# A change to a kernel

A Trainium2 kernel in raw Bass. Each change is traced through the code before it is run; then its result is given, and at the end why.

## The inputs

From the reference program:

~~~python
kernel_name = 'mk_gnn_resnorm_d2_gnn_r8_3d297f'
~~~

The reference program's inputs, by name, type and shape:

~~~text
x: float32 [6250, 256]
src: int32 [100000]
dst: int32 [100000]
L0_gnn_Wq: float32 [256, 256]
L0_gnn_Wk: float32 [256, 256]
L0_gnn_Wv: float32 [256, 256]
L0_gnn_ln_g: float32 [256]
L0_gnn_ln_b: float32 [256]
L0_gnn_W1: float32 [256, 1024]
L0_gnn_b1: float32 [1024]
L0_gnn_prelu_alpha: float32 [1024]
L0_gnn_W2: float32 [1024, 256]
L0_gnn_b2: float32 [256]
L1_gnn_W: float32 [256, 256]
L1_gnn_b: float32 [256]
~~~

## The kernel

This version passes the check below. Parts that the changes do not touch are left out, as marked.

~~~python
from contextlib import ExitStack
import concourse.bass as bass
from concourse import mybir
ALU = mybir.AluOpType
ACT = mybir.ActivationFunctionType
AX = mybir.AxisListType
F32 = mybir.dt.float32
BF16 = mybir.dt.bfloat16
I32 = mybir.dt.int32
P = 128
N_NODES, F, HEADS = 6250, 256, 8
DH = F // HEADS
N_EDGES = 100000
HID = 4 * F
HC = HID // P
FC = F // P
BIG = 1.0e30
EPS = 1e-5
WINS = -(-N_NODES // P)
WINS_PAD = WINS + 1
NODES_PAD = WINS_PAD * P
NO_NODE = WINS * P
TILES = -(-N_EDGES // P)
TROWS = 112
TPR = -(-TILES // TROWS)
TILES_PAD = TROWS * TPR
GS = 4
RING = 4
LAP = GS * RING
assert LAP * HEADS == P
SLOTS = -(-(TILES + WINS - 1) // (2 * LAP)) * 2 * LAP
SLOTS_TAB = -(-SLOTS // P) * P
SC = SLOTS_TAB // P
LAPS = SLOTS // LAP
AW = F + HEADS + 1
RW = F + AW
ENDS = 2 * LAP + 1
assert SLOTS % (2 * LAP) == 0 and SLOTS_TAB >= SLOTS + LAP and TILES_PAD >= TILES
def wait(eng, sem, value):
    if not isinstance(value, int) or value > 0:
        eng.wait_ge(sem, value)
def laps(eng, body, count):
    body(0, False)
    with eng.Fori(1, count - 1) as i:
        body(i, False)
    body(count - 1, True)
class Shared:
    def __init__(self, nc, life):
        self.nc, self.life = nc, life
    def sb(self, name, shape, dt, life):
        return life.enter_context(self.nc.sbuf_tensor(name, shape, dt))
    def ps(self, name, shape, dt, life):
        return life.enter_context(self.nc.psum_tensor(name, shape, dt))
    def sem(self, name):
        return self.life.enter_context(self.nc.semaphore(name))
def build(nc, x, xT, edges, wqkv, ln_g, ln_b, w1, b1, alpha, w2, b2, wT, bl, out):
    with ExitStack() as top:
# ... lines 58 to 60 left out
        e.kv_rows = nc.dram_tensor("kv_rows", (NODES_PAD, 2 * F), F32).ap()
        e.x1_rows = nc.dram_tensor("x1_rows", (WINS * P, F), F32).ap()
        e.cut_rows = nc.dram_tensor("cut_rows", (SLOTS_TAB, P + 1), F32).ap()
        e.src_idx = e.sb("src_idx", [P, SLOTS_TAB], I32, top)
        e.neg_loc = e.sb("neg_loc", [P, SLOTS_TAB], F32, top)
        e.win_at = e.sb("win_at", [P, SLOTS_TAB], I32, top)
        e.iota_f = e.sb("iota_f", [P, P], F32, top)
        e.ident_f = e.sb("ident_f", [P, P], F32, top)
        e.ident_b = e.sb("ident_b", [P, P], BF16, top)
        e.eps_col = e.sb("eps_col", [P, 1], F32, top)
        e.stage = e.sb("stage", [P, 2, RING, GS], I32, top)
# ... lines 72 to 87 left out
def build_tables(nc, e):
    with ExitStack() as ctx:
# ... lines 90 to 130 left out
        def _(sp):
            sp.dma_start(ed[:], e.edges.rearrange("(p t) c -> p t c", p=TROWS)).then_inc(ed_in, 16)
            sp.wait_ge(tab_d, 23)
            sp.dma_start(e.cut_rows.rearrange("(c p) r -> p c r", p=P), cut[:]).then_inc(cut_out, 16)
            sp.wait_ge(cut_out, 16)
        @block.gpsimd
        def _(pool):
# ... lines 138 to 145 left out
            pool.iota(e.iota_f[:], [[1, P]], base=0, channel_multiplier=0,
                      allow_small_or_imprecise_dtypes=True).then_inc(consts, 1)
            pool.memset(e.ident_f[:], 0.0).then_inc(consts, 1)
            pool.memset(e.head_eq[:], 1.0).then_inc(consts, 1)
            pool.memset(e.eps_col[:], EPS).then_inc(consts, 1)
# ... lines 151 to 160 left out
            pool.affine_select(e.head_eq[:].rearrange("p (h s) -> p h s", s=LAP),
                               e.head_eq[:].rearrange("p (h s) -> p h s", s=LAP),
                               [[LAP, HEADS], [0, LAP]], ALU.is_ge, 0.0, base=LAP - 1,
                               channel_multiplier=-1).then_inc(consts, 1)
            pool.wait_ge(tab_d, 14)
# ... lines 166 to 170 left out
        def _(dve):
            done = [0]
            def step(ins):
                done[0] += 1
                ins.then_inc(tab_d, 1)
                dve.wait_ge(tab_d, done[0])
# ... lines 177 to 207 left out
            step(dve.tensor_scalar(cut[:, :, 1:P], cut[:, :, 1:P], -BIG, None, ALU.mult))
            step(dve.tensor_tensor(end_diag[:], e.ident_f[:].unsqueeze(1).unsqueeze(1).to_broadcast([P, 2, SC, P]),
                                   key[:, :, P - 1::1 - P].rearrange("p c e -> p e c").unsqueeze(3).to_broadcast(
                                       [P, 2, SC, P]), ALU.mult))
            dve.wait_ge(tab_pe, 4)
            half = SLOTS_TAB // 2
            for n in range(2):
                cols = slice(n * half, (n + 1) * half)
                step(dve.tensor_copy(e.win_at[:, cols], ps_row[:, n, 0:half]))
            for c in range(SC):
                dve.wait_ge(tab_pe, 5 + c)
                step(dve.tensor_copy(e.src_idx[:, c * P:(c + 1) * P], ps_t[:, c % 4, 0, :]))
                step(dve.tensor_scalar(e.neg_loc[:, c * P:(c + 1) * P], ps_t[:, c % 4, 1, :], -1.0, None, ALU.mult))
            step(dve.tensor_copy(e.ident_b[:], e.ident_f[:]))
            step(dve.tensor_reduce(e.slot_sel[:], e.ident_f[:].rearrange("p (h s) -> p s h", s=LAP),
                                   AX.X, ALU.add))
            dve.wait_ge(tab_pe, 5 + SC)
# ... lines 225 to 244 left out
            step(dve.tensor_scalar(e.apart[:], e.apart[:], -BIG, None, ALU.mult))
            step(dve.tensor_scalar(first_win[:], e.win_at[:, 0:SLOTS:LAP], -float(P), -1.0, ALU.mult, ALU.add))
            step(dve.tensor_tensor(e.first_loc[:], end_key[:, 1, 0:SLOTS:LAP], first_win[:], ALU.add))
        @block.tensor
        def _(pe):
# ... lines 250 to 271 left out
            for c in range(SC):
                if c >= 4:
                    pe.wait_ge(tab_d, 26 + 2 * (c - 3))
                pe.transpose(ps_t[:, c % 4, 0, :], src_f[:, c, :], e.ident_f[:])
                pe.transpose(ps_t[:, c % 4, 1, :], loc_f[:, c, :], e.ident_f[:]).then_inc(tab_pe, 1)
            pe.wait_ge(tab_d, 26 + 2 * SC)
            flat = end_diag[:].rearrange("p e c n -> p (e c n)")
# ... lines 279 to 282 left out
QB = 5
QLAPS = WINS_PAD // (2 * QB)
Q_SCALE = float(F) ** -0.5
def project(nc, e):
    assert WINS_PAD % (2 * QB) == 0 and Q_SCALE == 2.0 ** -4
    with ExitStack() as ctx:
        xt = e.sb("xt", [P, 2, FC, QB * P], F32, ctx)
# ... lines 290 to 303 left out
        def _(sp):
            def load(i, b):
                wait(sp, projected, (2 * i + b - 1) * QB)
                sp.dma_start(xt[:, b], xT_v[:, :, bass.ds((2 * i + b) * (QB * P), QB * P)]).then_inc(xt_in[b], 16)
            def store(i, b):
                sp.wait_ge(kv_copied, (2 * i + b + 1) * QB)
                sp.dma_start(kv_v[:, bass.ds((2 * i + b) * QB, QB), :], kv_sb[:, b]).then_inc(kv_stored[b], 16)
            def lap(i, last):
                for b in range(2):
                    store(i, b)
                    if not last:
                        load(i + 1, b)
# ... lines 316 to 341 left out
        def _(act):
            def lap(i, last):
                for b in range(2):
                    wait(act, kv_stored[b], 16 * i)
                    for m in range(QB):
                        done = (2 * i + b) * QB + m
                        par = (b * QB + m) % 2
                        act.wait_ge(projected, done + 1)
                        act.activation(kv_sb[:, b, m, :], ps_kv[:, par, :], ACT.Copy).then_inc(kv_copied, 1)
            laps(act, lap, QLAPS)
        @block.vector
        def _(dve):
            def lap(i, last):
                for t in range(2 * QB):
                    done = 2 * QB * i + t
                    dve.wait_ge(projected, done + 1)
                    dve.tensor_scalar(e.q_all[:, bass.ds(done * F, F)], ps_q[:, t % 2, 0:F], Q_SCALE, None,
                                      ALU.mult).then_inc(q_kept, 1)
            laps(dve, lap, QLAPS)
def edge_laps(eng, turn):
    turn(0, 0, 2)
    turn(0, 1, 2)
    with eng.Fori(1, LAPS // 2 - 1) as i:
        turn(i, 0, 2)
        turn(i, 1, 2)
    turn(LAPS // 2 - 1, 0, 1)
    turn(LAPS // 2 - 1, 1, 0)
def following(i, par, by):
    return (i + (par + by) // 2, (par + by) % 2)
def edge_attention(nc, e):
    with ExitStack() as ctx:
        kv = e.sb("kv", [P, 2, RING, GS, RW], F32, ctx)
        hot_s = e.sb("hot_s", [P, 2, GS, P], BF16, ctx)
        hot_t = e.sb("hot_t", [P, 2, GS, P], F32, ctx)
        hot_m = e.sb("hot_m", [P, 2, GS, P], F32, ctx)
        score = e.sb("score", [P, HEADS, LAP], F32, ctx)
        below = e.sb("below", [P, HEADS, LAP], F32, ctx)
        cut = e.sb("cut_in", [P, 2, P + 1], F32, ctx)
        run = e.sb("run", [P, P], F32, ctx)
        run_b = e.sb("run_b", [P, P], F32, ctx)
        top_m = e.sb("top_m", [P, P], F32, ctx)
        spread = e.sb("spread", [P, ENDS], F32, ctx)
        cand = e.sb("cand", [P, 2, ENDS], F32, ctx)
        end_max = e.sb("end_max", [P, 2], F32, ctx)
        drop = e.sb("drop", [P, 2], F32, ctx)
        node_hot = e.sb("node_hot", [P, P], F32, ctx)
        head_drop = e.sb("head_drop", [P, HEADS], F32, ctx)
        rescale = e.sb("rescale", [P, HEADS], F32, ctx)
        ps_hot = e.ps("ps_hot", [P, 2, GS, P], BF16, ctx)
        ps_lap = e.ps("ps_lap", [P, 512], F32, ctx)
        ps_q = e.ps("ps_q2", [P, 2, 2, F], F32, ctx)
        ps_sum = e.ps("ps_sum", [P, GS, 512], F32, ctx)
        turned_score = ps_lap[:, 0:P]
        turned_m = ps_lap[:, P:2 * P]
        all_ends = ps_lap[:, 2 * P:2 * P + ENDS]
        node_drop = ps_lap[:, 3 * P:3 * P + HEADS]
        staged = e.sem("staged")
        rows_in = [[e.sem(f"rows_in{b}{g}") for g in range(RING)] for b in range(2)]
        pool_turns = e.sem("pool_turns")
        act_turns = e.sem("act_turns")
        cut_in = [e.sem("cut_in0"), e.sem("cut_in1")]
        cleared = e.sem("cleared")
        s_far = e.sem("s_far")
        hot_s_made = e.sem("hot_s_made")
        hot_turned = e.sem("hot_turned")
        hot_t_copied = e.sem("hot_t_copied")
        q_picked = e.sem("q_picked")
        multiplied = e.sem("multiplied")
        scored = e.sem("scored")
        score_turned = e.sem("score_turned")
        spread_made = e.sem("spread_made")
        ends_spread = e.sem("ends_spread")
# ... lines 414 to 417 left out
        m_turned = e.sem("m_turned")
        below_made = e.sem("below_made")
        exps_put = e.sem("exps_put")
        drop_rows_made = e.sem("drop_rows_made")
# ... lines 422 to 428 left out
        block = ctx.enter_context(nc.Block())
        def group_no(i, par, g):
            return (2 * i + par) * RING + g
        @block.sync
        def _(sp):
            def turn(i, par, left):
                wait(sp, m_made, 2 * i + par - 1)
                for h in range(HEADS):
                    sp.dma_start(cut[h * LAP:(h + 1) * LAP, par, :],
                                 e.cut_rows[bass.ds((2 * i + par) * LAP, LAP), :]).then_inc(cut_in[par], 16)
            edge_laps(sp, turn)
        @block.gpsimd
        def _(pool):
            def turn(i, par, left):
                for g in range(RING):
                    n = group_no(i, par, g)
                    pool.wait_ge(staged, n + 1)
                    wait(pool, summed, GS * (n - 2 * RING + 1))
                    pool.sem_inc(pool_turns, 1)
                    for j in range(GS):
                        pool.indirect_dma_start(out=kv[:, par, g, j, 0:2 * F], out_offset=None, in_=e.kv_rows[:, :],
                                                in_offset=bass.IndirectOffsetOnAxis(ap=e.stage[:, par, g, j:j + 1],
                                                                                    axis=0)
                                                ).then_inc(rows_in[par][g], 16)
            edge_laps(pool, turn)
        @block.scalar
        def _(act):
            def stage_lap(i, par):
                for g in range(RING):
                    wait(act, rows_in[par][g], 16 * GS * i)
                    act.sem_inc(act_turns, 1)
                    act.activation(e.stage[:, par, g, :], e.src_idx[:, bass.ds(group_no(i, par, g) * GS, GS)],
                                   ACT.Copy).then_inc(staged, 1)
            def make_hot(i, par, g, hot, far, made, free_sem, free_value):
                n = group_no(i, par, g)
                wait(act, free_sem, free_value)
                act.sem_inc(act_turns, 1)
                for j in range(GS):
                    ins = act.activation(hot[:, g % 2, j, :], e.iota_f[:], ACT.Abs,
                                         bias=e.neg_loc[:, bass.ds(n * GS + j, 1)])
                ins.then_inc(far, 1)
                act.wait_ge(far, n + 1)
                act.activation(hot[:, g % 2], hot[:, g % 2], ACT.Relu, bias=1.0, scale=-1.0).then_inc(made, 1)
            def hot_for_score(i, par, g):
                make_hot(i, par, g, hot_s, s_far, hot_s_made, hot_turned, group_no(i, par, g) - 1)
            def hot_for_sum(i, par, g):
                make_hot(i, par, g, hot_m, m_far, hot_m_made, summed, GS * (group_no(i, par, g) - 1))
            def copy_turned(i, par, g):
                n = group_no(i, par, g)
                act.wait_ge(hot_turned, n + 1)
                wait(act, q_picked, 2 * (n - 1))
                act.activation(hot_t[:, g % 2], ps_hot[:, g % 2], ACT.Copy).then_inc(hot_t_copied, 1)
            def exps(i, par):
                lap = 2 * i + par
                act.wait_ge(dropped, lap + 1)
                act.activation(drop[:, 1:2], drop[:, 0:1], ACT.Exp).then_inc(drop_exp, 1)
                act.wait_ge(below_made, lap + 1)
                act.activation(kv[:, par].rearrange("p g j w -> p (g j) w")[:, :, 2 * F:2 * F + HEADS],
                               below[:].rearrange("p h s -> p s h"), ACT.Exp).then_inc(exps_put, 1)
            def prepare(i, par, g):
                hot_for_score(i, par, g)
                copy_turned(i, par, g)
            def turn(i, par, left):
                for g in range(RING):
                    hot_for_sum(i, par, g)
                    if g < RING - 1:
                        if left:
                            prepare(*following(i, par, 1), g + 1)
                    elif left > 1:
                        prepare(*following(i, par, 2), 0)
                if left > 1:
                    stage_lap(*following(i, par, 2))
                if left:
                    exps(*following(i, par, 1))
            stage_lap(0, 0)
            stage_lap(0, 1)
            for g in range(RING):
                prepare(0, 0, g)
            prepare(0, 1, 0)
            act.wait_ge(cleared, 3)
            exps(0, 0)
            edge_laps(act, turn)
        @block.vector
        def _(dve):
            regs = [dve.alloc_register(f"sum_win{j}") for j in range(GS)]
            lap_reg = dve.alloc_register("lap_win")
            LAP_STEPS = 6
            def score_group(i, par, g):
                n = group_no(i, par, g)
                dve.wait_ge(rows_in[par][g], 16 * GS * (i + 1))
                for half in range(2):
                    dve.wait_ge(q_picked, 2 * n + half + 1)
                    rows = kv[:, par, g, 2 * half:2 * half + 2, 0:F]
                    dve.tensor_tensor(rows, rows, ps_q[:, half], ALU.mult).then_inc(multiplied, 1)
                if g == 0:
                    wait(dve, below_made, 2 * i + par)
                dve.wait_ge(multiplied, 2 * n + 2)
                dve.tensor_reduce(score[:, :, g * GS:(g + 1) * GS].rearrange("p h j -> p j h"),
                                  kv[:, par, g, :, 0:F].rearrange("p j (h d) -> p j h d", d=DH),
                                  AX.X, ALU.add).then_inc(scored, 1)
            def weigh_group(i, par, g):
                if g == 0:
                    dve.wait_ge(exps_put, 2 * i + par + 1)
                rows = kv[:, par, g, :, F:2 * F].rearrange("p j (h d) -> p j h d", d=DH)
                dve.tensor_tensor(rows, rows,
                                  kv[:, par, g, :, 2 * F:2 * F + HEADS].unsqueeze(3).to_broadcast([P, GS, HEADS, DH]),
                                  ALU.mult).then_inc(weighed, 1)
            def add_slots(i, par, g, slots):
                n = group_no(i, par, g)
                for j in slots:
                    if j == 0:
                        dve.reg_load(regs, e.win_at[0:1, bass.ds(n * GS, GS)])
                    win = dve.snap(regs[j], min_val=0, max_val=WINS_PAD - 1)
                    dve.wait_ge(summed, GS * n + j + 1)
                    wait(dve, added, GS * n + j)
                    dst = e.acc[:, bass.ds(win * AW, AW)]
                    dve.tensor_tensor(dst, dst, ps_sum[:, j, 0:AW], ALU.add).then_inc(added, 1)
            def own_ends(i, par):
                lap = 2 * i + par
                dve.wait_ge(cut_in[par], 16 * HEADS * (i + 1))
                dve.wait_ge(score_turned, lap + 1)
                dve.tensor_tensor_scan(run[:], cut[:, par, 0:P], turned_score, -BIG, ALU.add,
                                       ALU.max).then_inc(lap_d, 1)
                dve.tensor_tensor_scan(run_b[:, ::-1], cut[:, par, P:0:-1], turned_score[:, ::-1], -BIG, ALU.add,
                                       ALU.max).then_inc(lap_d, 1)
                dve.wait_ge(lap_d, LAP_STEPS * lap + 2)
                dve.tensor_scalar(spread[:, 0:LAP], e.slot_sel[:], run[:, P - 1:P], None,
                                  ALU.mult).then_inc(lap_d, 1)
                dve.tensor_scalar(spread[:, LAP:2 * LAP], e.slot_sel[:], run_b[:, 0:1], None,
                                  ALU.mult).then_inc(spread_made, 1)
            def maxima(i, par):
                lap = 2 * i + par
                dve.wait_ge(ends_spread, lap + 1)
                dve.tensor_tensor(cand[:], e.apart[:, bass.ds(lap, 1)].rearrange("p l a b -> p (l a) b"),
                                  all_ends.unsqueeze(1).to_broadcast([P, 2, ENDS]), ALU.add).then_inc(lap_d, 1)
                dve.wait_ge(lap_d, LAP_STEPS * lap + 4)
                dve.tensor_reduce(end_max[:], cand[:], AX.X, ALU.max).then_inc(lap_d, 1)
                dve.wait_ge(lap_d, LAP_STEPS * lap + 5)
                dve.tensor_tensor_scan(run[:], cut[:, par, 0:P], turned_score, end_max[:, 0:1], ALU.add,
                                       ALU.max).then_inc(lap_d, 1)
                dve.scalar_tensor_tensor(drop[:, 0:1], all_ends[:, ENDS - 1:ENDS], end_max[:, 0:1],
                                         e.goes_on[:, bass.ds(lap, 1)], ALU.subtract, ALU.mult).then_inc(dropped, 1)
                dve.wait_ge(lap_d, LAP_STEPS * lap + 6)
                dve.tensor_tensor_scan(top_m[:, ::-1], cut[:, par, P:0:-1], run[:, ::-1], end_max[:, 1:2], ALU.add,
                                       ALU.max).then_inc(m_made, 1)
                dve.wait_ge(m_made, lap + 1)
                dve.tensor_tensor(spread[:, ENDS - 1:ENDS], top_m[:, P - 1:P], e.slot_sel[:, LAP - 1:LAP],
                                  ALU.mult).then_inc(rescale_d, 1)
            def take_maxima(i, par):
                lap = 2 * i + par
                dve.wait_ge(m_turned, lap + 1)
                dve.tensor_tensor(below[:].rearrange("p h s -> p (h s)"), score[:].rearrange("p h s -> p (h s)"),
                                  turned_m, ALU.subtract).then_inc(below_made, 1)
                dve.tensor_scalar(node_hot[:], e.iota_f[:], e.first_loc[:, bass.ds(lap, 1)], None,
                                  ALU.is_equal).then_inc(rescale_d, 1)
                dve.wait_ge(drop_exp, lap + 1)
                own = e.ident_f[:, 0:P:LAP]
                dve.scalar_tensor_tensor(head_drop[:], own, drop[:, 1:2], own, ALU.mult,
                                         ALU.subtract).then_inc(drop_rows_made, 1)
            RESCALE_STEPS = 5
            def bring_down(i, par):
                lap = 2 * i + par
                dve.wait_ge(node_dropped, lap + 1)
                dve.reg_load(lap_reg, e.win_at[0:1, bass.ds(lap * LAP, 1)])
                win = dve.snap(lap_reg, min_val=0, max_val=WINS_PAD - 1)
                dve.tensor_scalar(rescale[:], node_drop, 1.0, None, ALU.add).then_inc(rescale_d, 1)
                dve.wait_ge(rescale_d, RESCALE_STEPS * lap + 3)
                wait(dve, added, LAP * lap)
                sums = e.acc[:, bass.ds(win * AW, F)].rearrange("p (h d) -> p h d", d=DH)
                dve.tensor_tensor(sums, sums, rescale[:].unsqueeze(2).to_broadcast([P, HEADS, DH]),
                                  ALU.mult).then_inc(rescale_d, 1)
                exps = e.acc[:, bass.ds(win * AW + F, HEADS)]
                dve.tensor_tensor(exps, exps, rescale[:], ALU.mult).then_inc(rescale_d, 1)
                dve.wait_ge(rescale_d, RESCALE_STEPS * lap + 5)
            def turn(i, par, left):
                nxt = following(i, par, 1)
                bring_down(i, par)
                for g in range(RING):
                    if left:
                        score_group(*nxt, g)
                    weigh_group(i, par, g)
                    if g > 0:
                        add_slots(i, par, g - 1, range(GS))
                if left:
                    own_ends(*nxt)
                add_slots(i, par, RING - 1, range(0, 2))
                if left:
                    maxima(*nxt)
                add_slots(i, par, RING - 1, range(2, GS))
                if left:
                    take_maxima(*nxt)
            dve.memset(e.acc[:], 0.0).then_inc(cleared, 1)
            dve.memset(kv[:, :, :, :, RW - 1:RW], 1.0).then_inc(cleared, 1)
            dve.memset(spread[:], 0.0).then_inc(cleared, 1)
            dve.wait_ge(cleared, 3)
            for g in range(RING):
                score_group(0, 0, g)
            own_ends(0, 0)
            maxima(0, 0)
            take_maxima(0, 0)
            edge_laps(dve, turn)
        @block.tensor
        def _(pe):
            regs = [pe.alloc_register(f"pick_win{j}") for j in range(GS)]
            def turn_hot(i, par, g):
                n = group_no(i, par, g)
                pe.wait_ge(hot_s_made, n + 1)
                wait(pe, hot_t_copied, n - 1)
                for j in range(GS):
                    mm = pe.transpose(ps_hot[:, g % 2, j, :], hot_s[:, g % 2, j, :], e.ident_b[:])
                mm.then_inc(hot_turned, 1)
            def pick_q(i, par, g):
                n = group_no(i, par, g)
                pe.reg_load(regs, e.win_at[0:1, bass.ds(n * GS, GS)])
                pe.wait_ge(hot_t_copied, n + 1)
                for half in range(2):
                    wait(pe, multiplied, 2 * n + half - 1)
                    for j in range(2 * half, 2 * half + 2):
                        win = pe.snap(regs[j], min_val=0, max_val=WINS_PAD - 1)
                        mm = pe.matmul(ps_q[:, half, j % 2, :], hot_t[:, g % 2, j, :],
                                       e.q_all[:, bass.ds(win * F, F)], start=True, stop=True)
                    mm.then_inc(q_picked, 1)
            def sum_group(i, par, g):
                n = group_no(i, par, g)
                pe.wait_ge(hot_m_made, n + 1)
                pe.wait_ge(weighed, n + 1)
                for j in range(GS):
                    wait(pe, added, GS * (n - 1) + j + 1)
                    pe.matmul(ps_sum[:, j, 0:AW], hot_m[:, g % 2, j, :], kv[:, par, g, j, F:RW],
                              start=True, stop=True).then_inc(summed, 1)
            def turn_score(i, par):
                lap = 2 * i + par
                pe.wait_ge(scored, RING * (lap + 1))
                wait(pe, below_made, lap)
                pe.transpose(turned_score, score[:].rearrange("p h s -> p (h s)"), e.ident_f[:]).then_inc(score_turned, 1)
            def spread_ends(i, par):
                pe.wait_ge(spread_made, 2 * i + par + 1)
                pe.matmul(all_ends, e.head_eq[:], spread[:], start=True, stop=True).then_inc(ends_spread, 1)
            def turn_m(i, par):
                lap = 2 * i + par
                pe.wait_ge(m_made, lap + 1)
                pe.transpose(turned_m, top_m[:], e.ident_f[:]).then_inc(m_turned, 1)
            def drop_nodes(i, par):
                pe.wait_ge(drop_rows_made, 2 * i + par + 1)
                pe.matmul(node_drop, node_hot[:], head_drop[:], start=True, stop=True).then_inc(node_dropped, 1)
            def turn(i, par, left):
                nxt = following(i, par, 1)
                for g in range(RING):
                    if left:
                        if g < RING - 1:
                            turn_hot(*nxt, g + 1)
                        if g > 0:
                            pick_q(*nxt, g)
                    sum_group(i, par, g)
                if left:
                    turn_score(*nxt)
                    if left > 1:
                        turn_hot(*following(i, par, 2), 0)
                    spread_ends(*nxt)
                    if left > 1:
                        pick_q(*following(i, par, 2), 0)
                    turn_m(*nxt)
                    drop_nodes(*nxt)
            pe.wait_ge(cleared, 3)
            turn_hot(0, 0, 0)
            for g in range(RING):
                if g < RING - 1:
                    turn_hot(0, 0, g + 1)
                pick_q(0, 0, g)
            turn_score(0, 0)
            turn_hot(0, 1, 0)
            spread_ends(0, 0)
            pick_q(0, 1, 0)
            turn_m(0, 0)
            drop_nodes(0, 0)
            edge_laps(pe, turn)
def edge_mean(nc, e):
    with ExitStack() as ctx:
        r_buf = e.sb("r_buf", [P, RING, GS, F], F32, ctx)
        hot = e.sb("hot", [P, 2, GS, P], F32, ctx)
        ps_sum = e.ps("ps_mean", [P, 2, GS, 512], F32, ctx)
        staged = e.sem("r_staged")
        rows_in = [e.sem(f"r_rows_in{g}") for g in range(RING)]
        pool_turns = e.sem("r_pool_turns")
        act_turns = e.sem("r_act_turns")
        cleared = e.sem("r_cleared")
        far = e.sem("r_far")
# ... lines 716 to 720 left out
        def _(pool):
            def lap(i, last):
                for g in range(RING):
                    n = i * RING + g
                    pool.wait_ge(staged, n + 1)
                    wait(pool, summed, GS * (n - RING + 1))
                    pool.sem_inc(pool_turns, 1)
                    for j in range(GS):
                        pool.indirect_dma_start(out=r_buf[:, g, j, :], out_offset=None, in_=e.x1_rows[:, :],
                                                in_offset=bass.IndirectOffsetOnAxis(ap=e.stage[:, 0, g, j:j + 1],
                                                                                    axis=0)
                                                ).then_inc(rows_in[g], 16)
            laps(pool, lap, LAPS)
        @block.scalar
        def _(act):
            def stage_group(i, g):
                act.activation(e.stage[:, 0, g, :], e.src_idx[:, bass.ds(i * LAP + g * GS, GS)],
                               ACT.Copy).then_inc(staged, 1)
            def lap(i, last):
                for g in range(RING):
                    n = i * RING + g
                    wait(act, summed, GS * (n - 1))
                    act.sem_inc(act_turns, 1)
                    for j in range(GS):
                        ins = act.activation(hot[:, g % 2, j, :], e.iota_f[:], ACT.Abs,
                                             bias=e.neg_loc[:, bass.ds(n * GS + j, 1)])
                    ins.then_inc(far, 1)
                    act.wait_ge(far, n + 1)
                    act.activation(hot[:, g % 2], hot[:, g % 2], ACT.Relu, bias=1.0, scale=-1.0).then_inc(hot_made, 1)
                    if g == 0:
                        wait(act, rows_in[RING - 1], 16 * GS * i)
                        act.sem_inc(act_turns, 1)
                        stage_group(i, RING - 1)
                    elif not last:
                        act.wait_ge(rows_in[g - 1], 16 * GS * (i + 1))
                        act.sem_inc(act_turns, 1)
                        stage_group(i + 1, g - 1)
            for g in range(RING - 1):
# ... lines 759 to 761 left out
        def _(dve):
            regs = [dve.alloc_register(f"mean_win{j}") for j in range(GS)]
            def lap(i, last):
                for g in range(RING):
                    n = i * RING + g
                    dve.reg_load(regs, e.win_at[0:1, bass.ds(n * GS, GS)])
                    for j in range(GS):
                        win = dve.snap(regs[j], min_val=0, max_val=WINS_PAD - 1)
                        dve.wait_ge(summed, GS * n + j + 1)
                        wait(dve, added, GS * n + j)
                        dst = e.acc[:, bass.ds(win * AW, F)]
                        dve.tensor_tensor(dst, dst, ps_sum[:, g % 2, j, 0:F], ALU.add).then_inc(added, 1)
            dve.memset(e.acc[:], 0.0).then_inc(cleared, 1)
# ... lines 775 to 777 left out
        def _(pe):
            def lap(i, last):
                for g in range(RING):
                    n = i * RING + g
                    pe.wait_ge(rows_in[g], 16 * GS * (i + 1))
                    pe.wait_ge(hot_made, n + 1)
                    wait(pe, added, GS * (n - 1))
                    for j in range(GS):
                        pe.matmul(ps_sum[:, g % 2, j, 0:F], hot[:, g % 2, j, :], r_buf[:, g, j, :],
                                  start=True, stop=True).then_inc(summed, 1)
            laps(pe, lap, LAPS)
PAIRS = -(-WINS // 2)
NLAPS = (PAIRS - 1) // 2
assert 2 * NLAPS == PAIRS - 1 and WINS % 2 == 1
def pair_laps(eng, body):
    body(0, 0, 2, 2, 2)
    body(1, 1, 2, 2, 2)
    with eng.Fori(1, NLAPS - 1) as i:
        body(2 * i, 0, 2, 2, 2)
        body(2 * i + 1, 1, 2, 2, 2)
    body(PAIRS - 3, 0, 2, 2, 1)
    body(PAIRS - 2, 1, 2, 1, 0)
    body(PAIRS - 1, 0, 1, 0, 0)
LN_STEPS = 7
def layer_norm(dve, step, dst, src, mv, stats, nw, settled, var_ready, std_ready, count):
    for w in range(nw):
        step(dve.bn_stats(stats[:, w, :], src[:, w, :]), w == nw - 1)
    dve.sem_inc(settled, 1)
    for w in range(nw):
        step(dve.bn_aggr(mv[:, w, 0:2], stats[:, w, :]), w == nw - 1)
    dve.sem_inc(var_ready, 1)
    dve.wait_ge(std_ready, count)
    step(dve.reciprocal(mv[:, 0:nw, 3:4], mv[:, 0:nw, 2:3]))
    for w in range(nw):
        step(dve.tensor_scalar(dst[:, w, :], src[:, w, :], mv[:, w, 0:1], mv[:, w, 3:4],
                               ALU.subtract, ALU.mult), w == nw - 1)
def root(act, mv, nw, eps_col, var_ready, std_ready, count):
    act.wait_ge(var_ready, count)
    act.activation(mv[:, 0:nw, 2:3], mv[:, 0:nw, 1:2], ACT.Sqrt, bias=eps_col).then_inc(std_ready, 1)
def node_ffn(nc, e):
    with ExitStack() as ctx:
# ... lines 819 to 828 left out
        hid = e.sb("hid", [P, HC, 2 * P], F32, ctx)
        zr = e.sb("zr", [P, 2, HEADS], F32, ctx)
        t0 = e.sb("t0", [P, 2, F], F32, ctx)
        mv = e.sb("mv", [P, 2, 4], F32, ctx)
# ... lines 833 to 858 left out
        def _(sp):
            sp.dma_start(w1_sb[:], e.w1.rearrange("(c p) n -> p c n", p=P)).then_inc(par_in, 16)
            sp.dma_start(w2_sb[:], e.w2.rearrange("(c p) n -> p c n", p=P)).then_inc(par_in, 16)
            for k, col in enumerate((e.b1, e.alpha)):
                sp.dma_start(cols[:, k, :], col).then_inc(par_in, 16)
            for k, row in enumerate((e.ln_g, e.ln_b, e.b2)):
                sp.dma_start(rows[:, k, :], row.to_broadcast([P, F])).then_inc(par_in, 16)
            def body(n, par, nw, nxt, nxt2):
                wait(sp, x1_made, n - 1)
                sp.dma_start(x_in[:, par, 0:nw, :], x_v[:, bass.ds(2 * n, nw), :]).then_inc(x_ld[par], 16)
            pair_laps(sp, body)
        @block.gpsimd
        def _(pool):
            def body(n, par, nw, nxt, nxt2):
                pool.wait_ge(x1_made, n + 1)
                pool.dma_start(x1_v[:, bass.ds(2 * n, nw), :], x1_s[:, bass.ds(2 * n, nw), :]).then_inc(x1_out, 16)
            pair_laps(pool, body)
            pool.wait_ge(x1_out, 16 * PAIRS)
        @block.vector
        def _(dve):
            done = [0]
            def pre(n, par, nw, step):
                root_no = 3 * n - 1 if not isinstance(n, int) or n > 0 else 1
                a = e.acc[:, bass.ds(2 * n * AW, nw * AW)].rearrange("p (w a) -> p w a", a=AW)
                h = t0[:, 0:nw]
                step(dve.tensor_scalar(zr[:, 0:nw], a[:, :, F:F + HEADS], 0.5, None, ALU.max))
                step(dve.reciprocal(zr[:, 0:nw], zr[:, 0:nw]))
                step(dve.tensor_tensor(h.rearrange("p w (h d) -> p w h d", d=DH),
                                       a[:, :, 0:F].rearrange("p w (h d) -> p w h d", d=DH),
                                       zr[:, 0:nw].unsqueeze(3).to_broadcast([P, nw, HEADS, DH]), ALU.mult))
                dve.wait_ge(x_ld[par], 8 * (n - par) + 16)
                step(dve.tensor_tensor(h, h, x_in[:, par, 0:nw], ALU.add))
                layer_norm(dve, step, h, h, mv, stats, nw, settled, var_ready, std_ready, root_no)
                step(dve.tensor_tensor(h, h, rows[:, 0:1, :].to_broadcast([P, nw, F]), ALU.mult))
                step(dve.tensor_tensor(rst[:, par, 0:nw], h, rows[:, 1:2, :].to_broadcast([P, nw, F]), ALU.add))
                dve.sem_inc(rst_made, 1)
            def prelu(n, nw):
                wait(dve, ffn_mm, n)
                for hc in range(HC):
                    dve.wait_ge(relu_d, HC * n + hc + 1)
                    dve.scalar_tensor_tensor(hid[:, hc, 0:nw * P], relu_n[:, hc, 0:nw * P], neg[:, 1, hc:hc + 1],
                                             relu_p[:, hc, 0:nw * P], ALU.mult, ALU.add).then_inc(hid_made, 1)
# ... lines 901 to 915 left out
            def counted(base):
                k = [0]
                def step(ins, last=True):
                    k[0] += 1
                    ins.then_inc(vec_d, 1)
                    if last:
                        dve.wait_ge(vec_d, base + k[0])
                return step
            PRE = 6 + LN_STEPS
            POST = 4 + 2 * LN_STEPS
            FEWER = 3
            def body(n, par, nw, nxt, nxt2):
                if not isinstance(n, int) or n > 0:
                    post(n - 1, 1 - par, 2, counted(1 + (n + 1) * PRE + (n - 1) * POST - (0 if nxt else FEWER)))
                prelu(n, nw)
                if nxt:
                    pre(n + 1, 1 - par, nxt, counted(1 + (n + 1) * PRE + n * POST))
# ... lines 933 to 943 left out
        def _(act):
            act.wait_ge(neg_made, 1)
            act.wait_ge(par_in, 16 * 7)
            def relus(n, nw, chunks):
                for hc in chunks:
                    act.wait_ge(hid_mm, HC * n + hc + 1)
                    if hc == 0:
                        wait(act, hid_made, HC * n)
                    act.activation(relu_p[:, hc, 0:nw * P], ps_h[:, hc % 4, 0:nw * P], ACT.Relu,
                                   bias=cols[:, 0, hc:hc + 1])
                    act.activation(relu_n[:, hc, 0:nw * P], ps_h[:, hc % 4, 0:nw * P], ACT.Relu,
                                   bias=neg[:, 0, hc:hc + 1], scale=-1.0).then_inc(relu_d, 1)
            def copy_turned(n, par, nw):
                act.wait_ge(rst_turned, n + 1)
                act.activation(rst_t[:, par, :, 0:nw * P], ps_tr[:, :, 0:nw * P], ACT.Copy).then_inc(rst_copied, 1)
            def take_root(nw, count):
                root(act, mv, nw, e.eps_col[:], var_ready, std_ready, count)
            def body(n, par, nw, nxt, nxt2):
                later = not isinstance(n, int) or n > 0
                relus(n, nw, range(0, 3))
                if later:
                    take_root(2, 3 * n)
                relus(n, nw, range(3, 6))
                if later:
                    take_root(2, 3 * n + 1)
                relus(n, nw, range(6, HC))
                if nxt:
                    take_root(nxt, 3 * n + 2)
                    copy_turned(n + 1, 1 - par, nxt)
# ... lines 973 to 980 left out
            def turn(n, par, nw):
                pe.wait_ge(rst_made, n + 1)
                for w in range(nw):
                    for c in range(FC):
                        mm = pe.transpose(ps_tr[:, c, w * P:(w + 1) * P], rst[:, par, w, c * P:(c + 1) * P],
                                          e.ident_f[:])
                mm.then_inc(rst_turned, 1)
# ... lines 988 to 1006 left out
def node_out(nc, e):
    with ExitStack() as ctx:
# ... lines 1009 to 1035 left out
        def _(sp):
            sp.dma_start(wt_sb[:], e.wT.rearrange("(c p) n -> p c n", p=P)).then_inc(par_in, 16)
            sp.dma_start(bl_row[:, 0, :], e.bl.to_broadcast([P, F])).then_inc(par_in, 16)
            def body(n, par, nw, nxt, nxt2):
                sp.wait_ge(res_made, n + 1)
                if nw == 2:
                    sp.dma_start(out_v[:, bass.ds(2 * n, 2), :], res[:, par]).then_inc(res_out[par], 16)
                else:
                    rest = N_NODES - full
                    sp.dma_start(e.out[full:N_NODES, :], res[0:rest, par, 0, :]).then_inc(res_out[par], 16)
# ... lines 1046 to 1049 left out
        def _(dve):
            STEPS = 1 + LN_STEPS
            def take_mean(n, par, nw):
                wait(dve, mean_turned, n - 1)
                for w in range(nw):
                    ins = dve.tensor_scalar(mean[:, par, w, :], e.acc[:, bass.ds((2 * n + w) * AW, F)],
                                            e.cnt_rec[:, bass.ds(2 * n + w, 1)], None, ALU.mult)
                ins.then_inc(mean_made, 1)
            def body(n, par, nw, nxt, nxt2):
                k = [0]
                def step(ins, last=True):
                    k[0] += 1
                    ins.then_inc(vec_d, 1)
                    if last:
                        dve.wait_ge(vec_d, n * STEPS + k[0])
# ... lines 1065 to 1080 left out
        def _(act):
            def copy_turned(n, par, nw):
                act.wait_ge(mean_turned, n + 1)
                wait(act, y_mm, n - 1)
                act.activation(mean_t[:, par, :, 0:nw * P], ps_tr[:, par, :, 0:nw * P],
                               ACT.Copy).then_inc(mean_copied, 1)
            def body(n, par, nw, nxt, nxt2):
                if nxt:
                    copy_turned(n + 1, 1 - par, nxt)
                root(act, mv, nw, e.eps_col[:], var_ready, std_ready, n + 1)
            copy_turned(0, 0, 2)
            pair_laps(act, body)
# ... lines 1093 to 1095 left out
            def turn(n, par, nw):
                pe.wait_ge(mean_made, n + 1)
                wait(pe, mean_copied, n - 1)
                for w in range(nw):
                    for c in range(FC):
                        mm = pe.transpose(ps_tr[:, par, c, w * P:(w + 1) * P], mean[:, par, w, c * P:(c + 1) * P],
                                          e.ident_f[:])
                mm.then_inc(mean_turned, 1)
            def body(n, par, nw, nxt, nxt2):
                if nxt:
                    turn(n + 1, 1 - par, nxt)
                pe.wait_ge(mean_copied, n + 1)
                wait(pe, y_read, n - 1)
                for w in range(nw):
                    for c in range(FC):
                        mm = pe.matmul(ps_y[:, par, w, 0:F], mean_t[:, par, c, w * P:(w + 1) * P], wt_sb[:, c, :],
                                       start=(c == 0), stop=(c == FC - 1))
                mm.then_inc(y_mm, 1)
            turn(0, 0, 2)
            pair_laps(pe, body)
_INS = ["x", "xT", "edges", "wqkv", "ln_g", "ln_b", "w1", "b1", "alpha", "w2", "b2", "wT", "bl"]
def kernel(**inputs):
# ... lines 1118 to 1145 left out
    args = [nc.dram_tensor(f"in_{k}", arrays[f"in_{k}"].shape, mybir.dt.from_np(arrays[f"in_{k}"].dtype),
                           kind="ExternalInput").ap() for k in _INS]
    args.append(nc.dram_tensor("out_0", (N_NODES, F), F32, kind="ExternalOutput").ap())
# ... lines 1149 to 1152 left out
~~~

## The check

Each version is built for the chip and then run in the instruction-level simulator with its race detector on. The run must end, and the outputs must be finite and agree with the reference within bounds. A version can fail by a data race, a semaphore race, a deadlock, NaN or inf, wrong values, a read of memory that it has not written, or a refusal by the build. The simulator fills memory that was never written with NaN and refuses most reads of bytes that still belong to an earlier tile. The race detector takes semaphore waits and drains, with what follows from them, as order. Queue order serves between TensorE's matmuls and transposes, except in the row-tile case below; on another engine it does not order a compute instruction's write after an earlier compute instruction's read, whatever the distance. It also counts as data races, when nothing orders them, two engines on one PSUM bank and 32-partition quadrant, reads included; two matmuls from different row tiles of one tiling mode into one bank and quadrant; and two Pool instructions in which different Q7 cores both read or both write the same 16 partitions, the cores being counted from each operand's start partition. A wait on an engine's compute instruction covers its earlier compute instructions. Most reads of SBUF or PSUM bytes last written under another tensor's name are refused, padding included.

## Change 1, to the kernel above

~~~diff
--- before.py
+++ after.py
@@ -368,13 +368,16 @@
     turn(LAPS // 2 - 1, 1, 0)
 def following(i, par, by):
     return (i + (par + by) // 2, (par + by) % 2)
+def ahead(i, par, g, by):
+    n = par * RING + g + by
+    return (i + n // (2 * RING), n // RING % 2, n % RING)
 def edge_attention(nc, e):
     with ExitStack() as ctx:
         kv = e.sb("kv", [P, 2, RING, GS, RW], F32, ctx)
         hot_s = e.sb("hot_s", [P, 2, GS, P], BF16, ctx)
         hot_t = e.sb("hot_t", [P, 2, GS, P], F32, ctx)
         hot_m = e.sb("hot_m", [P, 2, GS, P], F32, ctx)
-        score = e.sb("score", [P, HEADS, LAP], F32, ctx)
+        score = e.sb("score", [P, 2, HEADS, LAP], F32, ctx)
         below = e.sb("below", [P, HEADS, LAP], F32, ctx)
         cut = e.sb("cut_in", [P, 2, P + 1], F32, ctx)
         run = e.sb("run", [P, P], F32, ctx)
@@ -442,7 +445,7 @@
             def turn(i, par, left):
                 for g in range(RING):
                     n = group_no(i, par, g)
-                    pool.wait_ge(staged, n + 1)
+                    pool.wait_ge(staged, 2 * i + par + 1)
                     wait(pool, summed, GS * (n - 2 * RING + 1))
                     pool.sem_inc(pool_turns, 1)
                     for j in range(GS):
@@ -456,9 +459,9 @@
             def stage_lap(i, par):
                 for g in range(RING):
                     wait(act, rows_in[par][g], 16 * GS * i)
-                    act.sem_inc(act_turns, 1)
-                    act.activation(e.stage[:, par, g, :], e.src_idx[:, bass.ds(group_no(i, par, g) * GS, GS)],
-                                   ACT.Copy).then_inc(staged, 1)
+                act.sem_inc(act_turns, 1)
+                act.activation(e.stage[:, par].rearrange("p g j -> p (g j)"),
+                               e.src_idx[:, bass.ds((2 * i + par) * LAP, LAP)], ACT.Copy).then_inc(staged, 1)
             def make_hot(i, par, g, hot, far, made, free_sem, free_value):
                 n = group_no(i, par, g)
                 wait(act, free_sem, free_value)
@@ -485,26 +488,26 @@
                 act.wait_ge(below_made, lap + 1)
                 act.activation(kv[:, par].rearrange("p g j w -> p (g j) w")[:, :, 2 * F:2 * F + HEADS],
                                below[:].rearrange("p h s -> p s h"), ACT.Exp).then_inc(exps_put, 1)
-            def prepare(i, par, g):
-                hot_for_score(i, par, g)
-                copy_turned(i, par, g)
             def turn(i, par, left):
-                for g in range(RING):
-                    hot_for_sum(i, par, g)
-                    if g < RING - 1:
-                        if left:
-                            prepare(*following(i, par, 1), g + 1)
-                    elif left > 1:
-                        prepare(*following(i, par, 2), 0)
                 if left > 1:
                     stage_lap(*following(i, par, 2))
+                for g in range(RING):
+                    after = RING * (left + 1) - 1 - g
+                    if after >= 7:
+                        hot_for_score(*ahead(i, par, g, 7))
+                    if after >= 6:
+                        copy_turned(*ahead(i, par, g, 6))
+                    if after >= 1:
+                        hot_for_sum(*ahead(i, par, g, 1))
                 if left:
                     exps(*following(i, par, 1))
             stage_lap(0, 0)
             stage_lap(0, 1)
-            for g in range(RING):
-                prepare(0, 0, g)
-            prepare(0, 1, 0)
+            hot_for_score(0, 0, 0)
+            for n in range(6):
+                hot_for_score(*ahead(0, 0, n, 1))
+                copy_turned(*ahead(0, 0, n, 0))
+            hot_for_sum(0, 0, 0)
             act.wait_ge(cleared, 3)
             exps(0, 0)
             edge_laps(act, turn)
@@ -513,17 +516,19 @@
             regs = [dve.alloc_register(f"sum_win{j}") for j in range(GS)]
             lap_reg = dve.alloc_register("lap_win")
             LAP_STEPS = 6
-            def score_group(i, par, g):
+            def multiply_group(i, par, g):
                 n = group_no(i, par, g)
                 dve.wait_ge(rows_in[par][g], 16 * GS * (i + 1))
                 for half in range(2):
                     dve.wait_ge(q_picked, 2 * n + half + 1)
                     rows = kv[:, par, g, 2 * half:2 * half + 2, 0:F]
                     dve.tensor_tensor(rows, rows, ps_q[:, half], ALU.mult).then_inc(multiplied, 1)
+            def score_group(i, par, g):
+                n = group_no(i, par, g)
                 if g == 0:
-                    wait(dve, below_made, 2 * i + par)
+                    wait(dve, below_made, 2 * i + par - 1)
                 dve.wait_ge(multiplied, 2 * n + 2)
-                dve.tensor_reduce(score[:, :, g * GS:(g + 1) * GS].rearrange("p h j -> p j h"),
+                dve.tensor_reduce(score[:, par, :, g * GS:(g + 1) * GS].rearrange("p h j -> p j h"),
                                   kv[:, par, g, :, 0:F].rearrange("p j (h d) -> p j h d", d=DH),
                                   AX.X, ALU.add).then_inc(scored, 1)
             def weigh_group(i, par, g):
@@ -533,11 +538,10 @@
                 dve.tensor_tensor(rows, rows,
                                   kv[:, par, g, :, 2 * F:2 * F + HEADS].unsqueeze(3).to_broadcast([P, GS, HEADS, DH]),
                                   ALU.mult).then_inc(weighed, 1)
-            def add_slots(i, par, g, slots):
+            def add_slots(i, par, g):
                 n = group_no(i, par, g)
-                for j in slots:
-                    if j == 0:
-                        dve.reg_load(regs, e.win_at[0:1, bass.ds(n * GS, GS)])
+                dve.reg_load(regs, e.win_at[0:1, bass.ds(n * GS, GS)])
+                for j in range(GS):
                     win = dve.snap(regs[j], min_val=0, max_val=WINS_PAD - 1)
                     dve.wait_ge(summed, GS * n + j + 1)
                     wait(dve, added, GS * n + j)
@@ -577,7 +581,7 @@
             def take_maxima(i, par):
                 lap = 2 * i + par
                 dve.wait_ge(m_turned, lap + 1)
-                dve.tensor_tensor(below[:].rearrange("p h s -> p (h s)"), score[:].rearrange("p h s -> p (h s)"),
+                dve.tensor_tensor(below[:].rearrange("p h s -> p (h s)"), score[:, par].rearrange("p h s -> p (h s)"),
                                   turned_m, ALU.subtract).then_inc(below_made, 1)
                 dve.tensor_scalar(node_hot[:], e.iota_f[:], e.first_loc[:, bass.ds(lap, 1)], None,
                                   ALU.is_equal).then_inc(rescale_d, 1)
@@ -602,19 +606,22 @@
                 dve.wait_ge(rescale_d, RESCALE_STEPS * lap + 5)
             def turn(i, par, left):
                 nxt = following(i, par, 1)
-                bring_down(i, par)
                 for g in range(RING):
                     if left:
+                        if g > 0:
+                            multiply_group(*nxt, g)
                         score_group(*nxt, g)
+                    if g == 0:
+                        bring_down(i, par)
                     weigh_group(i, par, g)
                     if g > 0:
-                        add_slots(i, par, g - 1, range(GS))
+                        add_slots(i, par, g - 1)
                 if left:
                     own_ends(*nxt)
-                add_slots(i, par, RING - 1, range(0, 2))
-                if left:
+                    if left > 1:
+                        multiply_group(*following(i, par, 2), 0)
                     maxima(*nxt)
-                add_slots(i, par, RING - 1, range(2, GS))
+                add_slots(i, par, RING - 1)
                 if left:
                     take_maxima(*nxt)
             dve.memset(e.acc[:], 0.0).then_inc(cleared, 1)
@@ -622,8 +629,10 @@
             dve.memset(spread[:], 0.0).then_inc(cleared, 1)
             dve.wait_ge(cleared, 3)
             for g in range(RING):
+                multiply_group(0, 0, g)
                 score_group(0, 0, g)
             own_ends(0, 0)
+            multiply_group(0, 1, 0)
             maxima(0, 0)
             take_maxima(0, 0)
             edge_laps(dve, turn)
@@ -660,7 +669,7 @@
                 lap = 2 * i + par
                 pe.wait_ge(scored, RING * (lap + 1))
                 wait(pe, below_made, lap)
-                pe.transpose(turned_score, score[:].rearrange("p h s -> p (h s)"), e.ident_f[:]).then_inc(score_turned, 1)
+                pe.transpose(turned_score, score[:, par].rearrange("p h s -> p (h s)"), e.ident_f[:]).then_inc(score_turned, 1)
             def spread_ends(i, par):
                 pe.wait_ge(spread_made, 2 * i + par + 1)
                 pe.matmul(all_ends, e.head_eq[:], spread[:], start=True, stop=True).then_inc(ends_spread, 1)
@@ -674,31 +683,25 @@
             def turn(i, par, left):
                 nxt = following(i, par, 1)
                 for g in range(RING):
-                    if left:
-                        if g < RING - 1:
-                            turn_hot(*nxt, g + 1)
-                        if g > 0:
-                            pick_q(*nxt, g)
+                    after = RING * (left + 1) - 1 - g
+                    if after >= 6:
+                        turn_hot(*ahead(i, par, g, 6))
+                    if after >= 5:
+                        pick_q(*ahead(i, par, g, 5))
+                    if left and g == RING - 1:
+                        turn_score(*nxt)
                     sum_group(i, par, g)
                 if left:
-                    turn_score(*nxt)
-                    if left > 1:
-                        turn_hot(*following(i, par, 2), 0)
                     spread_ends(*nxt)
-                    if left > 1:
-                        pick_q(*following(i, par, 2), 0)
                     turn_m(*nxt)
                     drop_nodes(*nxt)
             pe.wait_ge(cleared, 3)
             turn_hot(0, 0, 0)
-            for g in range(RING):
-                if g < RING - 1:
-                    turn_hot(0, 0, g + 1)
-                pick_q(0, 0, g)
+            for n in range(5):
+                turn_hot(*ahead(0, 0, n, 1))
+                pick_q(*ahead(0, 0, n, 0))
             turn_score(0, 0)
-            turn_hot(0, 1, 0)
             spread_ends(0, 0)
-            pick_q(0, 1, 0)
             turn_m(0, 0)
             drop_nodes(0, 0)
             edge_laps(pe, turn)
~~~

### Trace

1. The hunks in order.
- `ahead` is new: it moves a group by `by`, wrapping laps.
- `score` gains a parity dimension (+512 bytes per partition).
- Pool waits for the same `staged` count in every group of a lap; `stage_lap` makes one 16-column ACTIVATE, one `staged` increment and one `act_turns` increment.
- ACT `turn` is reordered: score hots 7 ahead, `copy_turned` 6 ahead, sum hots 1 ahead. `prepare` is removed and the prologue rewritten. This touches `hot_s`, `ps_hot`, `hot_t`, `hot_m`.
- DVE: `multiply_group` is split from `score_group`; the `below_made` wait drops by one; `add_slots` handles whole groups; `bring_down` follows the first score.
- PE: `turn_score` and DVE's `take_maxima` use `score[:, par]`; `turn_hot` is 6 ahead, `pick_q` 5 ahead, `turn_score` comes before the last `sum_group`.

2. Staging. Can Pool read offsets too early, or is `stage` overwritten too soon? Turn L stages lap L+2 after waiting for `16 * GS * (i + 1)` on all four `rows_in[par][g]`, so lap L's gathers, which read those offsets, have landed. Lap 0's staging gives `staged` 1 and lap 1's gives 2; Pool waits for `2 * i + par + 1` = 1, 2, and at i=3, par=1 for 8. The single ACTIVATE covers 16 contiguous int32 on both sides. Counts match.

3. Semaphore race on `rows_in`? Lap L+2's gathers for group g wait `summed` for group n-8, which follows `weighed`, which follows DVE's own wait on that semaphore; ACT's wait precedes `staged`. Both readers have passed before a new increment.

4. The `score` parity. Lap L+2's score overwrites lap L's slot and waits `below_made` 2i+par-1 = L+1, meaning lap L's subtraction is done. PE's read of that slot is covered by DVE's `score_turned` wait in `own_ends(L)`. For lap 2 the value is 1, lap 0's increment. Ordered.

5. Deadlock? Let n be the current group. PE does `turn_hot(n+6)`, `pick_q(n+5)`, `sum_group(n)`. `pick_q(n+5)` needs group n+4 multiplied: DVE does that in step n before `weigh_group(n)`, or for g=0 at the end of the previous turn. At the turn's end `multiply_group` for 4L+8 needs `pick_q(4L+8)`, which PE issues at g=3 before `turn_score`, and rows gathered after group 4L was summed. `own_ends` needs `turn_score`, which needs the score of 4L+7, already issued on DVE. ACT reaches `exps(L+1)` after `hot_for_sum(4L+4)`, needing sums through 4L+2. No cycle. In the last turns `after` (3, 2, 1, 0 at left=0) stops every stream at the last group.

6. `ps_lap` bank. `turn_score(L+1)` now writes it at g=3 of turn L. Does `bring_down(L)`, which reads `node_drop` in that bank, finish first? `turn_score` waits `scored` at 4(L+2), incremented by a DVE compute instruction later than `bring_down(L)`, and a wait on an engine's compute instruction covers its earlier compute instructions. Later readers are closed by `spread_made`, `m_made` and `drop_rows_made`.

7. `ps_q`: each half is 2·256·4 = 2048 bytes, one bank. `pick_q` half 0 waits 2n-1 (previous group's half 0 multiplied), half 1 waits 2n. Each bank is free before PE writes it.

8. `ps_hot` is `[P, 2, GS, P]` BF16: 2·4·128·2 = 2048 bytes, so both `g % 2` halves share one bank. The PSUM page of the Trainium skill says that TensorE writing and ScalarE reading one bank and quadrant at once collide even on disjoint columns. PSUM totals 1+1+2+4 = 8 banks, so `ps_hot` occupies a single whole bank. The question is whether `turn_hot(m)` (write) is ordered against `copy_turned(m-1)` (read).

9. Before the change, `prepare` issued `hot_for_score(m-1)`, `copy_turned(m-1)`, then `hot_for_score(m)` on ACT. `turn_hot(m)` waits `hot_s_made` m+1, an increment of an ACT instruction after `copy_turned(m-1)`, which closed the pair. The explicit `wait(pe, hot_t_copied, n - 1)` covers only copies through m-2, enough for bytes but not for the bank.

10. After the change, the prologue issues `hot_for_score(0)`, then for n=0 `hot_for_score(1)` and only then `copy_turned(0)`. On PE: `turn_hot(0)`, `turn_hot(1)`, `pick_q(0)`.
- `turn_hot(1)` waits `hot_s_made` 2, incremented before `copy_turned(0)` in ACT's order; its `hot_t_copied` wait is for 0 and is dropped.
- `copy_turned(0)` waits `hot_turned` 1, given by `turn_hot(0)` only; its `q_picked` wait is negative and dropped.
- `pick_q(0)`, which waits for the copy, comes after `turn_hot(1)`.
So PE writes `ps_hot[:, 1]` while ACT may read `ps_hot[:, 0]`, all partitions, one bank. Both are released at about the moment the Relu for group 1 completes.

11. A middle trip: PE step n issues `turn_hot(n+6)`; ACT step n-1 issues `hot_for_score(n+6)` and then `copy_turned(n+5)`. Could another wait cover the copy? `pick_q(n+4)` covers copies through n+4. `sum_group(n-1)` waits on `hot_m_made` for group n-1, made in ACT step n-2. DVE's `multiplied` for n+3 leads back to the copy of n+3. None reaches `copy_turned(n+5)`, and that copy waits only for `hot_turned` n+6 and older picks. The pair stays unordered on every lap.

12. Remaining places. `hot_s`, `hot_t` and `hot_m` slots are each freed through the group two earlier. `exps(L+1)` overwrites lap L-1's weights after `below_made`, which follows DVE's `summed` waits. The new operands keep legal memories and partitions.

13. Weighing: data, counts and progress trace clean, so the values may even agree. The fault met first is the bank pair of step 10, at the very first groups of `edge_attention`, with no semaphore path either way on any schedule. A race detector that counts two engines on one bank and quadrant should report it. The forecast is a data race on the `ps_hot` bank.

Verdict before the run: it fails with a data race (chance of passing: 4 in 100).

### Result

The version failed with a data race.

~~~text
PsumBankConflict: PSUM bank conflict (core 0): Activation READ(ps_hot) and the earlier PE WRITE(ps_hot) both use PSUM bank 0, partitions 0-31, and nothing orders them: the earlier instruction is PE instruction #257 and engine Activation is only synchronized with PE instructions through #253.
Prior Instruction I-4146 :  PE Matmult out=[dt.bfloat16@ps_hot_set+896:[[1024, 128], [1, 128]]] in=[dt.bfloat16@ident_b_set:[[128, 128], [1, 128]], dt.bfloat16@hot_s_set+896:[[1024, 128], [1, 128]]] start_tensor_calc=True stop_tensor_calc=True is_transpose=True tile_size=(128, 128) tile_position=(0, 0)  update:S[hot_turned]++1
Current Instruction I-1374 : ACT Activation wait:S[hot_turned]>=1 out=[dt.float32@hot_t_set:[[1024, 128], [1, 512]]] in=[dt.bfloat16@ps_hot_set:[[1024, 128], [1, 512]], 0, 1, 0] func=ActivationFunctionType.Copy  update:S[hot_t_copied]++1
~~~

## Trying a fix

Step 10 found it: PE #257 is the last transpose of `turn_hot(1)`, writing `ps_hot` at +896, while Activation's `hot_turned` >= 1 reaches only #253, for `copy_turned(0)`. `turn_hot(n)` must wait for n copies; waiting there keeps the new ACT order.

~~~diff
--- before.py
+++ after.py
@@ -643,5 +643,5 @@
                 n = group_no(i, par, g)
                 pe.wait_ge(hot_s_made, n + 1)
-                wait(pe, hot_t_copied, n - 1)
+                wait(pe, hot_t_copied, n)
                 for j in range(GS):
                     mm = pe.transpose(ps_hot[:, g % 2, j, :], hot_s[:, g % 2, j, :], e.ident_b[:])
~~~

Waiting for n copies puts every read through group n-1 before `turn_hot(n)` writes the bank; `hot_turned` orders the reverse. `copy_turned(n - 1)` needs only `turn_hot(n - 1)` and older picks, and the following `pick_q(n - 1)` already needs that copy, so no cycle appears. Group 0 drops the wait. No space is added. The remaining risk is a second fault that the early stop hid; the `score`, `ps_lap` and `ps_q` counts trace clean. Chance of passing: 90 in 100.

The patched version passed the check.

The pass bears out the repair: with this one count raised, the simulator reports no second fault. The patched version was not run on a chip. It cures the fault in every turn and gives up only the overlap of `turn_hot(n)` with `copy_turned(n - 1)`. The forecast's "needs only `turn_hot(n - 1)` and older picks" fits that copy's own waits; ACT's order also puts it behind `hot_for_score(n)` and, at some groups, `stage_lap` or `exps`.

## Why change 1 failed

The deciding rule is that two engines on one PSUM bank and 32-partition quadrant collide even on disjoint columns. It stands in the check and on the PSUM page of the Trainium skill. Before the change `prepare` protected these lines, through the order that step 9 describes. That page reports `PSUM_COLLISION` and wrong read data on trn2, so a run on the chip would go wrong when the two accesses overlap.

The trace in hindsight. One step overstates. Step 11 says that no wait reaches `copy_turned(n+5)`, but it leaves out `drop_nodes`. When group n is the first of a lap, PE has just waited for `drop_rows_made`. That follows DVE's wait on `drop_exp`, which ACT increments in `exps` after issuing `copy_turned(n+5)`, so that one pair per lap is ordered. For the other three groups the gap is real.

Step 10 decided it, by taking the prologue's first groups and finding the pair free in both directions. Step 8 supplies the single bank, step 9 names the lost protection, and step 11 is right that every later full turn still has the gap, at g = 1 to 3; the run stopped at the first pair.

The patched version keeps the staging, the `score` parity and the `ps_lap` and `ps_q` hand-offs of steps 2 to 7, so its pass settles those doubts in the simulator. The PE order that step 5 argues from is also kept. Only the wait for a copy moves ahead of `turn_hot`, and the `pick_q` that follows already needed that copy.

To carry over. When a reordering lets a producer run one group further ahead, compute whether both halves of the double-buffered PSUM tile share a bank and a quadrant. If they do, check that waits put each write and the other engine's read of the other half in order, one way or the other. A wait sized for slot reuse is one group short of doing so.
